# A change to a kernel

A Trainium2 kernel in Tile for eight cores. Each change is traced through the code before it is run; then its result is given, and at the end why.

## The inputs

From the reference program:

~~~python
kernel_name = 'mk_recurrent_d1_jaxref_r8_0b3c7f'
~~~

The reference program's inputs, by name, type and shape, before any split over the cores:

~~~text
L0_attn_hidden_states: bfloat16 [2, 1024, 512]
L0_attn_Wq: bfloat16 [4096, 512]
L0_attn_Wk: bfloat16 [1024, 512]
L0_attn_Wv: bfloat16 [1024, 512]
L0_attn_Wo: bfloat16 [512, 4096]
L0_attn_Wg: bfloat16 [4096, 512]
L0_attn_Win: bfloat16 [32, 512]
L0_attn_dt_bias: bfloat16 [32]
L0_attn_A_log_bias: bfloat16 [32]
L0_attn_gnorm_w: bfloat16 [128]
L0_ffn_gate: bfloat16 [8, 16]
L0_ffn_kernel: bfloat16 [512, 512]
L0_ffn_bias: bfloat16 [512]
L0_ffn_lora_A: bfloat16 [16, 32, 512]
L0_ffn_lora_B: bfloat16 [16, 512, 32]
L0_ffn_lora_A_shared: bfloat16 [32, 512]
L0_ffn_lora_B_shared: bfloat16 [512, 32]
~~~

## The kernel

This version passes the check below.

~~~python
import numpy as np
import ml_dtypes
from concourse import bass, mybir
BF = mybir.dt.bfloat16
F32 = mybir.dt.float32
F16 = mybir.dt.float16
ACT = mybir.ActivationFunctionType
ALU = mybir.AluOpType
ALL = ("core_a", "core_b", "hbm")
GROUPS = [list(range(8))]
def input_shard_spec():
    return {
        "L0_attn_Wq": (ALL, None),
        "L0_attn_Wk": (ALL, None),
        "L0_attn_Wv": (ALL, None),
        "L0_attn_Wg": (ALL, None),
        "L0_attn_Win": (ALL, None),
        "L0_attn_Wo": (None, ALL),
        "L0_attn_dt_bias": (ALL,),
        "L0_attn_A_log_bias": (ALL,),
        "L0_ffn_kernel": (None, ALL),
        "L0_ffn_bias": (ALL,),
        "L0_ffn_lora_A": (None, None, ALL),
        "L0_ffn_lora_B": (None, ALL, None),
        "L0_ffn_lora_B_shared": (ALL, None),
    }
def bf(a):
    return np.asarray(a, np.float32).astype(ml_dtypes.bfloat16)
def rope_tables():
    inv = 1.0 / 10000.0 ** (np.arange(0, 128, 2, dtype=np.float32) / 128)
    ang = np.arange(1024, dtype=np.float32)[:, None] * inv
    cos = np.concatenate([np.cos(ang)] * 2, -1).T
    sin = np.concatenate([-np.sin(ang), np.sin(ang)], -1).T
    return np.ascontiguousarray(cos), np.ascontiguousarray(sin)
def kernel(tc, ins, outs):
    from contextlib import ExitStack
    with ExitStack() as es:
        build(tc, {k: v for k, v in ins.items()}, outs[0], es)
PIECES = [(0, 4), (4, 4), (8, 4), (12, 2), (14, 1), (15, 1)]
def build(tc, ins, out, es):
    nc = tc.nc
    V, A, P, T, S = nc.vector, nc.scalar, nc.gpsimd, nc.tensor, nc.sync
    g = {k[3:]: v for k, v in ins.items()}
    x = g["attn_hidden_states"]
    pid = nc.sync.partition_id()
    ii = np.arange(128)
    cos_np, sin_np = rope_tables()
    c_id = nc.inline_tensor(bf(np.eye(128)), "c_id")
    c_tri = nc.inline_tensor((ii[:, None] <= ii[None, :]).astype(np.float32), "c_tri")
    c_cos = nc.inline_tensor(cos_np, "c_cos")
    c_sin = nc.inline_tensor(sin_np, "c_sin")
    rr0 = np.zeros((128, 4, 128), np.float32)
    ll0 = np.zeros((128, 2, 128), np.float32)
    ll0[0:3] = 1.0
    for r in range(3, 23):
        rr0[r, (r - 3) % 4] = 1.0
    for r in range(1, 64):
        ll0[22 + r, 0, r] = 1.0
        ll0[22 + r, 1, 64 + r] = 1.0
        for half in range(2):
            rr0[22 + r, :, 64 * half : 64 * half + r] = -1e30
    ll0[86, 0, 64:] = 1.0
    rr0[86, :, 0:64] = -1e30
    c_rr = nc.inline_tensor(bf(rr0.reshape(128, 512)), "c_rr")
    c_ll = nc.inline_tensor(bf(ll0.reshape(128, 256)), "c_ll")
    sel = np.zeros((16, 4, 128), np.float32)
    for kt in range(4):
        for p in range(128):
            sel[4 * kt + p // 32, kt, p] = 1.0
    c_sel = nc.inline_tensor(bf(sel.reshape(16, 512)), "c_sel")
    dl = (ii[:, None] % 32 == np.arange(32)[None, :]).astype(np.float32)
    c_dl = nc.inline_tensor(bf(dl), "c_dl")
    const = es.enter_context(tc.tile_pool(name="const", bufs=1))
    work = es.enter_context(tc.tile_pool(name="work", bufs=2))
    ps = es.enter_context(tc.tile_pool(name="ps", bufs=1, space=bass.MemoryType.PSUM))
    dram = es.enter_context(tc.tile_pool(name="dram", bufs=1, space=bass.MemoryType.DRAM))
    def ct(shape, dt, name, tag=None, bufs=1):
        return const.tile(shape, dt, name=name, tag=tag or name, bufs=bufs)
    def wt(shape, dt, name, bufs=2):
        return work.tile(shape, dt, name=name, tag=name, bufs=bufs)
    def pt(tag, shape=(128, 512), dt=F32):
        if tag == "pa":
            rot[0] += 1
            tag = f"pa{rot[0] % 4}"
        return ps.tile(list(shape), dt, name=tag, tag=tag, bufs=1)
    rot = [0]
    def nothing():
        pass
    def load(eng, name, src, shape, dt=BF, tag=None, bufs=1):
        t = ct(shape, dt, name, tag, bufs)
        eng.dma_start(out=t[:], in_=src)
        return t
    ET = mybir.EngineType
    es.enter_context(tc.manual_schedule(engines={ET.PE, ET.Activation, ET.DVE, ET.Pool, ET.SP}))
    xt = ct([128, 2, 512], BF, "xt")
    for b in range(2):
        S.dma_start(out=xt[:, b, :], in_=x[b, bass.ds(pid * 128, 128), :])
    ident = load(A, "ident", c_id[:, :], [128, 128])
    win_n = load(A, "win_n", g["attn_Win"][:, :], [4, 512])
    al_b = load(A, "al_b", g["attn_A_log_bias"][None, :].broadcast_to((128, 4)), [128, 4])
    wk_n = load(A, "wk_n", g["attn_Wk"][:, :], [128, 512])
    dtb_b = load(A, "dtb_b", g["attn_dt_bias"][None, :].broadcast_to((128, 4)), [128, 4])
    wq_n = load(S, "wq_n", g["attn_Wq"].rearrange("(h p) k -> p h k", p=128), [128, 4, 512], tag="t4", bufs=4)
    cosT = ct([128, 1024], F32, "cosT")
    sinT = ct([128, 1024], F32, "sinT")
    S.dma_start(out=cosT[0:64, 0:512], in_=c_cos[0:64, 0:512])
    S.dma_start(out=sinT[0:64, 0:512], in_=c_sin[0:64, 0:512])
    llc = load(S, "llc", c_ll[:, :].rearrange("r (s j) -> r s j", s=2), [128, 2, 128])
    rrc = load(S, "rrc", c_rr[:, :].rearrange("r (h i) -> r h i", h=4), [128, 4, 128])
    def tables(name):
        index = {"exp_and_others": 0, "natural_log_exp_and_others": 6}[name]
        A.add_instruction(mybir.InstLoadActFuncSet(act_func_set_id=index, name=nc.get_next_instruction_name(), engine=ET.Activation))
    tables("natural_log_exp_and_others")
    mhalf = ct([128, 4], F32, "mhalf")
    V.memset(mhalf[:], -0.5)
    ones_f = ct([128, 128], F32, "ones_f")
    V.memset(ones_f[:], 1.0)
    ones_b = ct([128, 1], BF, "ones_b")
    V.memset(ones_b[:], 1.0)
    LL = ct([128, 2, 16, 128], BF, "LL")
    RR = ct([128, 2, 4, 8, 128], BF, "RR")
    idh = ct([128, 128], F16, "idh")
    V.tensor_copy(out=idh[:], in_=ident[:])
    wqT = ct([128, 4, 512], BF, "wqT")
    wgT = ct([128, 4, 512], BF, "wgT")
    wkT = ct([128, 4, 128], BF, "wkT")
    wvT = ct([128, 4, 128], BF, "wvT")
    wiT = ct([128, 4, 4], BF, "wiT")
    woT = ct([128, 4, 512], BF, "woT")
    def tr_small(dst, src_w, cp=A.copy):
        tp = pt("pa", (128, 512), BF)
        for k in range(4):
            T.transpose(out=tp[:, k * 128 : (k + 1) * 128], in_=src_w[:, k * 128 : (k + 1) * 128], identity=ident[:])
        cp(out=dst[:].rearrange("p k d -> p (k d)"), in_=tp[:])
    def tr_big(dst, src_w, k, eng, tag="pa"):
        tp = pt(tag, (128, 512), BF)
        for h in range(4):
            T.transpose(out=tp[:, h * 128 : (h + 1) * 128], in_=src_w[:, h, k * 128 : (k + 1) * 128], identity=ident[:])
        (A.copy if eng is A else V.tensor_copy)(out=dst[:, k, :], in_=tp[:])
    xna = [ct([128, 8, 4, 128], F16, f"xna{b}") for b in range(2)]
    mine = [ct([128, 4, 128], F16, f"mine{b}") for b in range(2)]
    st = ct([128, 2, 6], F32, "st")
    mv = ct([128, 2, 2], F32, "mv")
    rs = ct([128, 2], F32, "rs")
    xn = ct([128, 2, 512], F16, "xn")
    vr = ct([128, 2], F32, "vr")
    def var(b):
        V.bn_aggr(out=mv[:, b], in_=st[:, b])
        V.tensor_scalar(out=vr[:, b : b + 1], in0=mv[:, b, 1:2], scalar1=1e-5, scalar2=None, op0=ALU.add)
        P.tensor_tensor(out=rs[:, b : b + 1], in0=vr[:, b : b + 1], in1=mhalf[:, 0:1], op=ALU.pow)
    def norm(b):
        V.tensor_scalar(out=xn[:, b], in0=xt[:, b, :], scalar1=mv[:, b, 0:1], scalar2=rs[:, b : b + 1], op0=ALU.subtract, op1=ALU.mult)
        tp = pt("pa", (128, 512), F16)
        for k in range(4):
            T.transpose(out=tp[:, k * 128 : (k + 1) * 128], in_=xn[:, b, k * 128 : (k + 1) * 128], identity=idh[:])
        return tp
    def own(b, tp):
        V.tensor_copy(out=mine[b][:].rearrange("p k t -> p (k t)"), in_=tp[:])
    def spin_small(n):
        wp = pt("psY")
        for i in range(n):
            T.matmul(out=wp[:, 0:128], lhsT=ident[:], rhs=ident[:], start=True, stop=True)
    def spin(n, tag="psY"):
        wp = pt(tag)
        for i in range(n):
            T.matmul(out=wp[:], lhsT=ident[:], rhs=wk_n[:], start=True, stop=True)
    ae = ct([128, 2, 8, 64], BF, "ae")
    cm0 = tc.collective(replica_groups=GROUPS, shared_outs=[t[:] for t in xna] + [ae[:]], sems=3)
    cc = cc0 = cm0.__enter__()
    tp = pt("pa", (128, 4, 4), BF)
    for k in range(4):
        T.transpose(out=tp[:, k, :], in_=win_n[:, k * 128 : (k + 1) * 128], identity=ident[0:4, 0:4])
    A.copy(out=wiT[:], in_=tp[:])
    spin_small(10)
    tr_small(wkT, wk_n)
    V.bn_stats(out=st[:, 0], in_=xt[:, 0, :])
    var(0)
    V.bn_stats(out=st[:, 1], in_=xt[:, 1, :])
    spin(2)
    tp0 = norm(0)
    var(1)
    own(0, tp0)
    tri = ct([128, 128], F32, "tri")
    V.tensor_copy(out=tri[0:1, 0:1], in_=mine[0][0:1, 0, 0:1])
    S.dma_start(out=tri[:], in_=c_tri[:, :])
    wv_n = load(S, "wv_n", g["attn_Wv"][:, :], [128, 512])
    expA = ct([128, 4], F32, "expA")
    A.activation(out=expA[:], in_=al_b[:], func=ACT.Exp)
    tr_big(wqT, wq_n, 0, A)
    spin(1)
    own(1, norm(1))
    for b in range(2):
        inc = cc.remote_dma_broadcast_einops(xna[b][:], mine[b][:], remote_sem=cc.sems[b], repeat="R p k t -> S p R k t")
        cc.wait_inc(cc.sems[b], inc, acquire=[xna[b][:]])
    P.tensor_copy(out=cosT[64:128, 0:512], in_=cosT[0:64, 0:512])
    P.tensor_scalar(out=sinT[64:128, 0:512], in0=sinT[0:64, 0:512], scalar1=-1.0, scalar2=None, op0=ALU.mult)
    trs = ct([128, 128], F32, "trs")
    neg = ct([128, 128], BF, "neg")
    wg_n = ct([128, 4, 512], BF, "wg_n", tag="t4", bufs=4)
    V.tensor_copy(out=wg_n[0:1, 0, 0:1], in_=mine[1][0:1, 0, 0:1])
    S.dma_start(out=wg_n[:], in_=g["attn_Wg"].rearrange("(h p) k -> p h k", p=128))
    gate_t = load(S, "gate_t", g["ffn_gate"].rearrange("s n -> n s"), [16, 8])
    selc = load(S, "selc", c_sel[:, :], [16, 512])
    dlt = load(S, "dlt", c_dl[:, :], [128, 32])
    la = load(S, "la", g["ffn_lora_A"].rearrange("n r i -> (n r) i").rearrange("(t p) i -> p t i", p=128), [128, 4, 64])
    gnw = load(S, "gnw", g["attn_gnorm_w"][:, None], [128, 1])
    wo_n = load(S, "wo_n", g["attn_Wo"].rearrange("(t p) k -> p t k", p=128), [128, 4, 512], tag="t4", bufs=4)
    lb = load(S, "lb", g["ffn_lora_B"].rearrange("n o r -> o n r"), [64, 16, 32])
    las = load(S, "las", g["ffn_lora_A_shared"][:, :], [32, 512])
    lbs = load(S, "lbs", g["ffn_lora_B_shared"][:, :], [64, 32])
    kern = load(S, "kern", g["ffn_kernel"].rearrange("(t p) o -> p t o", p=128), [128, 4, 64])
    fb_b = load(S, "fb_b", g["ffn_bias"][None, :].broadcast_to((128, 64)), [128, 64])
    idf = ct([128, 128], F32, "idf")
    V.tensor_copy(out=idf[:], in_=ident[:])
    for k in range(1, 4):
        tr_big(wqT, wq_n, k, V if k == 2 else A)
    spin(4)
    for b in range(2):
        V.tensor_copy(out=RR[:, b], in_=rrc[:].unsqueeze(2).broadcast_to((128, 4, 8, 128)))
    A.copy(out=LL[:, 0], in_=llc[:, 0, :].unsqueeze(1).broadcast_to((128, 16, 128)))
    P.tensor_scalar(out=trs[:], in0=tri[:], scalar1=-1.0, scalar2=1.0, op0=ALU.mult, op1=ALU.add)
    P.tensor_scalar(out=neg[:], in0=tri[:], scalar1=1.0, scalar2=1e30, op0=ALU.subtract, op1=ALU.mult)
    P.tensor_copy(out=LL[:, 1], in_=llc[:, 1, :].unsqueeze(1).broadcast_to((128, 16, 128)))
    kT = ct([128, 2, 1024], F16, "kT")
    ktm = ct([128, 2, 8, 128], BF, "ktm")
    vtm = ct([128, 2, 8, 128], BF, "vtm")
    fsl = ct([128, 2, 8, 64], F32, "fsl")
    qT, sg = {}, {}
    def proj(wT, n0, Q):
        b, q = divmod(Q, 2)
        pp = pt("pa")
        for k in range(4):
            T.matmul(out=pp[:], lhsT=wT[:, k, n0 : n0 + 128], rhs=xna[b][:, 4 * q : 4 * q + 4, k, :], start=k == 0, stop=k == 3)
        return pp
    def rope(pp, cos, sin, dst):
        shape = list(pp.shape)
        held = {}
        def post(between=lambda: None, mid=lambda: None, eng=P):
            sw = wt([128, 512], F32, "sw", 3)
            flat = pp.rearrange("p n t -> p (n t)")
            A.copy(out=sw[0:64, :], in_=flat[64:128])
            between()
            A.copy(out=sw[64:128, :], in_=flat[0:64])
            mid()
            m1 = wt([128, 512], F32, "m1", 3)
            swv = sw[:].rearrange("p (n t) -> p n t", n=shape[1])
            m1v = m1[:].rearrange("p (n t) -> p n t", n=shape[1])
            V.tensor_tensor(out=m1v, in0=pp, in1=cos.unsqueeze(1).broadcast_to(shape), op=ALU.mult)
            eng.tensor_tensor(out=swv, in0=swv, in1=sin.unsqueeze(1).broadcast_to(shape), op=ALU.mult)
            held["x"] = (m1v, swv)
        def add(eng=V, t0=0, t1=shape[2]):
            m1v, swv = held["x"]
            eng.tensor_tensor(out=dst[:, :, t0:t1], in0=m1v[:, :, t0:t1], in1=swv[:, :, t0:t1], op=ALU.add)
        return post, add
    def do_v(Q):
        b, q = divmod(Q, 2)
        vp = pt("pa", (128, 4, 128))
        for j in range(4):
            for k in range(4):
                T.matmul(out=vp[:, j, :], lhsT=xna[b][:, 4 * q + j, k, :], rhs=wvT[:, k, :], start=k == 0, stop=k == 3)
        return (lambda: A.copy(out=vtm[:, b, 4 * q : 4 * q + 4, :], in_=vp[:])), None
    def do_k(Q):
        b, q = divmod(Q, 2)
        ts = slice(512 * q, 512 * q + 512)
        pp = proj(wkT, 0, Q)
        return rope(pp[:].unsqueeze(1), cosT[:, ts], sinT[:, ts], kT[:, b, ts].unsqueeze(1))
    def do_kt(Q):
        b, q = divmod(Q, 2)
        tp = pt("pa", (128, 512), F16)
        for j in range(4):
            c = 4 * q + j
            T.transpose(out=tp[:, j * 128 : (j + 1) * 128], in_=kT[:, b, c * 128 : (c + 1) * 128], identity=idh[:])
        return (lambda: A.copy(out=ktm[:, b, 4 * q : 4 * q + 4, :].rearrange("p c d -> p (c d)"), in_=tp[:])), None
    def proj_heads(wT, u, tag="pa"):
        b, c = divmod(u, 8)
        pp = pt(tag, (128, 4, 128))
        for h in range(4):
            for k in range(4):
                T.matmul(out=pp[:, h, :], lhsT=wT[:, k, 128 * h : 128 * h + 128], rhs=xna[b][:, c, k, :], start=k == 0, stop=k == 3)
        return pp
    def do_q(u, tag="pa"):
        c = u % 8
        qT[u] = ct([128, 4, 128], F16, f"qT{u}", tag="qT", bufs=4)
        ts = slice(128 * c, 128 * c + 128)
        return rope(proj_heads(wqT, u, tag)[:], cosT[:, ts], sinT[:, ts], qT[u][:])
    def do_g(u, split=False, tag="pa"):
        sg[u] = ct([128, 4, 128], BF, f"sg{u}", tag="sg", bufs=3)
        pp = proj_heads(wgT, u, tag)
        def post():
            th = wt([128, 4, 128], BF, "th")
            A.activation(out=th[:], in_=pp[:], func=ACT.Tanh, scale=0.5)
            if split:
                return th, pp
            V.scalar_tensor_tensor(out=sg[u][:], in0=th[:], scalar=1.0, in1=pp[:], op0=ALU.add, op1=ALU.mult)
        return post, None
    def finish_g(u, gate):
        V.scalar_tensor_tensor(out=sg[u][:], in0=gate[0][:], scalar=1.0, in1=gate[1][:], op0=ALU.add, op1=ALU.mult)
    def do_ffn(Q):
        b, q = divmod(Q, 2)
        fp = pt("pa", (128, 4, 64))
        for j in range(4):
            c = 4 * q + j
            for k in range(4):
                T.matmul(out=fp[:, j, :], lhsT=xna[b][:, c, k, :], rhs=weff[:, 4 * b + c // 2, k, :], start=k == 0, stop=k == 3)
        def post():
            fpre = wt([128, 4, 64], F32, "fpre", 1)
            V.tensor_tensor(out=fpre[:], in0=fp[:], in1=fb_b[:].unsqueeze(1).broadcast_to((128, 4, 64)), op=ALU.add)
            held["x"] = fpre
        def add():
            fpre = held["x"]
            fth = wt([128, 4, 64], F32, "fth", 1)
            A.activation(out=fth[:], in_=fpre[:], func=ACT.Tanh, scale=0.5)
            V.scalar_tensor_tensor(out=fsl[:, b, 4 * q : 4 * q + 4, :], in0=fth[:], scalar=1.0, in1=fpre[:], op0=ALU.add, op1=ALU.mult)
        held = {}
        return post, add
    state, Sm, qe, D, yps, ysqs, z1s, z2s, rstds, vws, parts, reds, fulls = ({} for _ in range(13))
    dt = ct([128, 2, 4, 8], F32, "dt")
    lnd = ct([128, 2, 4, 8], F32, "lnd")
    gg = ct([128, 2, 4, 8], F32, "gg")
    z = ct([128, 2, 4, 8], F32, "z")
    az = ct([128, 2, 4, 8], F32, "az")
    ggf = gg[:].rearrange("p b h c -> p b (h c)")
    rows = [ct([32, 9, 128], BF, f"rows{b}", tag="rows") for b in range(2)]
    dr = dram.tile([9, 64, 128], BF, name="dr", tag="dr")
    egb = [ct([128, 4, 1024], BF, f"egb{b}") for b in range(2)]
    wj = ct([128, 2, 4, 8], F32, "wj")
    dec = ct([128, 2, 4, 8], F32, "dec")
    def do_dt(b):
        dtp = pt("psS", (128, 8, 4))
        for c in range(8):
            for k in range(4):
                T.matmul(out=dtp[:, c, :], lhsT=xna[b][:, c, k, :], rhs=wiT[:, k, :], start=k == 0, stop=k == 3)
        V.tensor_tensor(out=z[:, b], in0=dtp[:].rearrange("p c h -> p h c"), in1=dtb_b[:].unsqueeze(2).broadcast_to((128, 4, 8)), op=ALU.add)
    def chain0(b):
        V.scalar_tensor_tensor(out=az[:, b], in0=z[:, b], scalar=-1.0, in1=z[:, b], op0=ALU.mult, op1=ALU.max)
        A.activation(out=az[:, b], in_=az[:, b], func=ACT.Exp, scale=-1.0)
    def chain1a(b):
        A.activation(out=az[:, b], in_=az[:, b], func=ACT.Ln, bias=1.0)
        V.scalar_tensor_tensor(out=dt[:, b], in0=z[:, b], scalar=0.0, in1=az[:, b], op0=ALU.max, op1=ALU.add)
        V.tensor_scalar(out=lnd[:, b], in0=dt[:, b], scalar1=1e-37, scalar2=None, op0=ALU.max)
        V.scalar_tensor_tensor(out=gg[:, b], in0=dt[:, b], scalar=-1.0, in1=expA[:].unsqueeze(2).broadcast_to((128, 4, 8)), op0=ALU.mult, op1=ALU.mult)
    def chain1b(b):
        A.activation(out=lnd[:, b], in_=lnd[:, b], func=ACT.Ln)
    gps, sdp = {}, {}
    def chain2a(b, tag):
        gp = gps[b] = pt(tag, (32, 2, 128))
        T.matmul(out=gp[:, 0, :], lhsT=ggf[:, b], rhs=tri[:], start=True, stop=True)
        T.matmul(out=gp[:, 1, :], lhsT=lnd[:, b].rearrange("p h c -> p (h c)"), rhs=idf[:], start=True, stop=True)
    def chain2b(b):
        gp, rw = gps[b], rows[b]
        r1 = wt([32, 2, 128], F32, "r1", 1)
        V.tensor_copy(out=rw[:, 0:7:6, :], in_=gp[:])
        V.tensor_tensor(out=r1[:], in0=gp[:], in1=rw[:, 0:7:6, :], op=ALU.subtract)
        V.tensor_copy(out=rw[:, 1:8:6, :], in_=r1[:])
        V.tensor_tensor(out=rw[:, 2, :], in0=r1[:, 0, :], in1=rw[:, 1, :], op=ALU.subtract)
        V.tensor_scalar(out=rw[:, 3:6, :], in0=rw[:, 0:3, :], scalar1=-1.0, scalar2=None, op0=ALU.mult)
        S.dma_start(out=dr[0:8, 32 * b : 32 * b + 32].rearrange("s r i -> r s i"), in_=rw[:, 0:8, :])
    def chain2c(b):
        A.activation(out=rows[b][:, 8, :], in_=gps[b][:, 0, :], func=ACT.Exp)
        S.dma_start(out=dr[8, 32 * b : 32 * b + 32], in_=rows[b][:, 8, :])
    def load_rows(b):
        rb = slice(32 * b, 32 * b + 32)
        S.dma_start(out=RR[0:3, b].rearrange("s h c i -> s (h c i)"), in_=dr[0:3, rb].rearrange("s r i -> s (r i)"))
        for half in range(2):
            S.dma_start(
                out=LL[3:23, half, 8 * b : 8 * b + 8].rearrange("r c i -> r (c i)"),
                in_=dr[3:8, rb].rearrange("s (h c) i -> s h (c i)", h=4),
            )
    def load_egb(Q):
        b, q = divmod(Q, 2)
        S.dma_start(
            out=egb[b][:, :, 512 * q : 512 * q + 512],
            in_=dr[8, 32 * b : 32 * b + 32].rearrange("(h c) i -> h (c i)", h=4)[:, 512 * q : 512 * q + 512].unsqueeze(0).broadcast_to((128, 4, 512)),
        )
    def chain3a(b, tag):
        sp = sdp[b] = pt(tag, (128, 3, 32))
        T.matmul(out=sp[:, 0, :], lhsT=trs[:], rhs=ggf[:, b], start=True, stop=True)
        T.matmul(out=sp[:, 1, :], lhsT=ones_f[:], rhs=ggf[:, b], start=True, stop=True)
    def chain3b(b):
        sp = sdp[b]
        A.activation(out=wj[:, b].rearrange("p h c -> p (h c)"), in_=sp[:, 0, :], func=ACT.Exp)
        A.activation(out=dec[:, b].rearrange("p h c -> p (h c)"), in_=sp[:, 1, :], func=ACT.Exp)
        V.tensor_tensor(out=wj[:, b], in0=wj[:, b], in1=dt[:, b], op=ALU.mult)
    def first_d():
        sp = sdp[0]
        T.matmul(out=sp[:, 2, :], lhsT=tri[:], rhs=ggf[:, 0], start=True, stop=True)
        dp = pt("psD", (128, 4, 128))
        for h in range(4):
            T.matmul(out=dp[:, h, :], lhsT=gg[:, 0, h, 0:1].broadcast_to((128, 128)), rhs=tri[:], start=True, stop=False)
            T.matmul(out=dp[:, h, :], lhsT=ident[:], rhs=neg[:], start=False, stop=True)
        bias = ct([128, 4], F32, "bias")
        V.tensor_tensor(out=bias[:], in0=lnd[:, 0, :, 0], in1=sp[:, 2, 0:32:8], op=ALU.subtract)
        def post():
            D[0] = wt([128, 4, 128], BF, "D")
            for h in range(4):
                A.activation(out=D[0][:, h, :], in_=dp[:, h, :], func=ACT.Exp, bias=bias[:, h : h + 1])
        return post
    gnf = ct([128, 1], F32, "gnf")
    def do_woT(h, eng):
        tp = pt("pa", (128, 512), BF)
        for o in range(4):
            T.transpose(out=tp[:, o * 128 : (o + 1) * 128], in_=wo_n[:, o, h * 128 : (h + 1) * 128], identity=ident[:])
        if eng is V:
            V.tensor_scalar(out=woT[:, h, :], in0=tp[:], scalar1=gnf[:], scalar2=None, op0=ALU.mult)
        else:
            A.activation(out=woT[:, h, :], in_=tp[:], func=ACT.Copy, scale=gnf[:])
    gts = ct([128, 4, 8], BF, "gts")
    gm = ct([128, 4, 8, 32], BF, "gm")
    lbT = ct([128, 4, 64], BF, "lbT")
    lbsT = ct([32, 64], BF, "lbsT")
    abe = ct([128, 4, 64], BF, "abe")
    be = abe[:, 2:4]
    base = ct([128, 4, 64], F32, "base")
    weff = ct([128, 8, 4, 64], BF, "weff")
    def ffn1(step):
        if step == 0:
            gtp = pt("psY", (128, 4, 8))
            for k in range(4):
                T.matmul(out=gtp[:, k, :], lhsT=selc[:, k * 128 : (k + 1) * 128], rhs=gate_t[:], start=True, stop=True)
            V.tensor_copy(out=gts[:], in_=gtp[:])
            return
        for k in range(2 * step - 2, 2 * step):
            V.tensor_tensor(
                out=gm[:, k], in0=gts[:, k, :].unsqueeze(2).broadcast_to((128, 8, 32)),
                in1=dlt[:].unsqueeze(1).broadcast_to((128, 8, 32)), op=ALU.mult,
            )
    def ffn1b():
        tp = pt("pa", (128, 4, 64), BF)
        for k in range(4):
            T.transpose(out=tp[:, k, :], in_=lb[:].rearrange("o n r -> o (n r)")[:, k * 128 : (k + 1) * 128], identity=ident[0:64, 0:64])
        A.copy(out=lbT[:], in_=tp[:])
        tp = pt("pa", (32, 64), BF)
        T.transpose(out=tp[:], in_=lbs[:], identity=ident[0:64, 0:64])
        A.copy(out=lbsT[:], in_=tp[:])
    def ffn2():
        pp = pt("pa", (128, 4, 64))
        for m in range(2):
            for i in range(2):
                for k in range(4):
                    T.matmul(
                        out=pp[:, 2 * i + m, :], lhsT=gm[:, k, 4 * m : 4 * m + 4, :].rearrange("p s r -> p (s r)"),
                        rhs=lbT[:, k, :] if i else la[:, k, :], start=k == 0, stop=k == 3,
                    )
        V.tensor_copy(out=abe[:], in_=pp[:])
    def ffn2_gather():
        inc = cc0.remote_dma_broadcast_einops(ae[:], abe[:, 0:2], remote_sem=cc0.sems[2], repeat="R p m f -> S p m R f")
        cc0.wait_inc(cc0.sems[2], inc, acquire=[ae[:]])
        cm0.__exit__(None, None, None)
    def ffn2_base():
        pp = pt("pa", (128, 4, 64))
        for k in range(4):
            T.matmul(out=pp[:, k, :], lhsT=las[:, k * 128 : (k + 1) * 128], rhs=lbsT[:], start=True, stop=True)
        V.tensor_tensor(out=base[:], in0=pp[:], in1=kern[:], op=ALU.add)
    def ffn3(s, tag="pc"):
        pp = pt(tag, (128, 4, 64))
        r0 = 32 * (s % 4)
        for k in range(4):
            T.matmul(
                out=pp[:, k, :], lhsT=ae[r0 : r0 + 32, s // 4, 2 * k : 2 * k + 2, :].rearrange("r a f -> r (a f)"),
                rhs=be[r0 : r0 + 32, s // 4, :], start=True, stop=True, tile_position=(r0, 0),
            )
        V.tensor_tensor(out=weff[:, s], in0=pp[:], in1=base[:], op=ALU.add)
    def place(u):
        b, c = divmod(u, 8)
        Q, j = divmod(u, 4)
        return b, c, Q, slice(c * 128, (c + 1) * 128), slice(j * 128, (j + 1) * 128)
    def do_d(u):
        b, c, Q, cs, js = place(u)
        dp = pt("psD" if u != 1 else "psY")
        for half in range(2):
            T.matmul(
                out=dp[:].rearrange("p (s h i) -> p s h i", s=2, h=4)[:, half], lhsT=LL[:, half, u, :],
                rhs=RR[:, b, :, c, 64 * half : 64 * half + 64], start=True, stop=True,
            )
        dps[u] = dp
    dps, sps = {}, {}
    def do_dexp(u):
        dp = dps[u]
        D[u] = wt([128, 4, 128], BF, "D")
        A.activation(
            out=D[u][:].rearrange("p h (s i) -> p s h i", s=2), in_=dp[:].rearrange("p (s h i) -> p s h i", s=2, h=4), func=ACT.Exp
        )
    def do_s(u):
        b, c, Q, cs, js = place(u)
        sp_ = pt("psS" if u != 1 else "pa")
        T.matmul(out=sp_[:], lhsT=kT[:, b, cs], rhs=qT[u][:], start=True, stop=True)
        sps[u] = sp_
    def do_sm(u):
        sp_ = sps[u]
        Sm[u] = wt([128, 4, 128], BF, "Sm")
        V.tensor_tensor(out=Sm[u][:].rearrange("p h i -> p (h i)"), in0=sp_[:], in1=D[u][:].rearrange("p h i -> p (h i)"), op=ALU.mult)
    def do_qe(u):
        b, c, Q, cs, js = place(u)
        if c > 0:
            qe[u] = wt([128, 4, 128], BF, "qe")
            V.tensor_tensor(out=qe[u][:], in0=qT[u][:], in1=egb[b][:, :, cs], op=ALU.mult)
    def do_y(u):
        b, c, Q, cs, js = place(u)
        yp = yps[u] = pt({0: "psD", 15: "pc"}.get(u, "psY"), (128, 4, 128))
        for h in range(4):
            T.matmul(out=yp[:, h, :], lhsT=vtm[:, b, c, :], rhs=Sm[u][:, h, :], start=True, stop=c == 0)
            if c > 0:
                T.matmul(out=yp[:, h, :], lhsT=state[b, c][:, h, :], rhs=qe[u][:, h, :], start=False, stop=True)
        ysqs[u] = wt([128, 4, 128], BF, "ysq")
        A.activation(out=ysqs[u][:], in_=yp[:], func=ACT.Square)
    def do_z1(u):
        b, c, Q, cs, js = place(u)
        yp = yps[u]
        z1s[u] = wt([128, 4, 128], BF, "z1")
        V.tensor_tensor(out=z1s[u][:], in0=yp[:], in1=sg[u][:], op=ALU.mult)
    def do_vw(u):
        b, c, Q, cs, js = place(u)
        if c < 7:
            vws[u] = wt([128, 4, 128], BF, "vw")
            if u == 0:
                P.tensor_tensor(
                    out=vws[u][:], in0=vtm[:, b, c, :].unsqueeze(1).broadcast_to((128, 4, 128)),
                    in1=wj[:, b, :, c].unsqueeze(2).broadcast_to((128, 4, 128)), op=ALU.mult,
                )
                return
            for h in range(4):
                A.activation(out=vws[u][:, h, :], in_=vtm[:, b, c, :], func=ACT.Copy, scale=wj[:, b, h, c : c + 1])
    sds = {}
    def do_sd(u):
        b, c, Q, cs, js = place(u)
        if 0 < c < 7:
            sds[u] = wt([128, 4, 128], F32, "sd", 2)
            P.tensor_tensor(out=sds[u][:], in0=state[b, c][:], in1=dec[:, b, :, c].unsqueeze(2).broadcast_to((128, 4, 128)), op=ALU.mult)
    cps = {}
    def do_cs(u):
        b, c, Q, cs, js = place(u)
        if c == 7:
            return
        cps[u] = pt("pc", (128, 4, 128))
        T.matmul(out=cps[u][:].rearrange("p h e -> p (h e)"), lhsT=ktm[:, b, c, :], rhs=vws[u][:].rearrange("p h e -> p (h e)"), start=True, stop=True)
    def do_state(u):
        b, c, Q, cs, js = place(u)
        if c == 7:
            return
        new = state[b, c + 1] = wt([128, 4, 128], BF, "state")
        if u == 0:
            V.tensor_copy(out=new[:], in_=cps[u][:])
        elif c == 0:
            A.copy(out=new[:], in_=cps[u][:])
        else:
            V.tensor_tensor(out=new[:], in0=cps[u][:], in1=sds[u][:], op=ALU.add)
    def do_ssq(u):
        ssp = pt("psS" if 0 < u < 13 else "pa", (128, 4))
        for h in range(4):
            T.matmul(out=ssp[:, h : h + 1], lhsT=ysqs[u][:, h, :], rhs=ones_b[:], start=True, stop=True)
        ms = wt([128, 4], F32, "ms")
        V.tensor_scalar(out=ms[:], in0=ssp[:], scalar1=1.0 / 128, scalar2=1e-5, op0=ALU.mult, op1=ALU.add)
        rstds[u] = wt([128, 4], BF, "rstd")
        P.tensor_tensor(out=rstds[u][:], in0=ms[:], in1=mhalf[:], op=ALU.pow)
    def do_rb(u, tag="pa", later=False):
        rb = pt(tag, (128, 4, 128))
        for h in range(4):
            T.matmul(out=rb[:, h, :], lhsT=rstds[u][:, h : h + 1].broadcast_to((128, 128)), rhs=ident[:], start=True, stop=True)
        z2s[u] = wt([128, 4, 128], BF, "z2")
        if u == 15:
            for h in range(0, 4, 2):
                V.tensor_tensor(out=z2s[u][:, h : h + 2], in0=rb[:, h : h + 2], in1=z1s[u][:, h : h + 2], op=ALU.mult)
            return
        def post():
            V.tensor_tensor(out=z2s[u][:], in0=rb[:], in1=z1s[u][:], op=ALU.mult)
        if later:
            return post
        post()
    def do_wo(u, tag="pa", between=nothing):
        op_ = pt(tag)
        for h in range(4):
            if h == 3:
                between()
            T.matmul(out=op_[:], lhsT=z2s[u][:, h, :], rhs=woT[:, h, :], start=h == 0, stop=h == 3)
        for i, (u0, n) in enumerate(PIECES):
            if u0 <= u < u0 + n:
                if u == u0:
                    parts[i] = ct([128, n, 512], BF, f"part{i}", tag="t4" if n == 4 else f"part{i}", bufs=4 if n == 4 else 1)
                A.copy(out=parts[i][:, u - u0, :], in_=op_[:])
    def new_full(p):
        big = p < 4
        fulls[p] = ct([128, PIECES[p][1], 8, 64], BF, f"full{p}", tag="full" if big else f"full{p}", bufs=2 if big else 1)
    landed = {}
    def open_last():
        for p in (3, 4, 5):
            new_full(p)
        for p in (4, 5):
            landed[p] = ct([128, 8, 64], BF, f"landed{p}", tag="t4", bufs=4)
        reds[3] = wt([128, 2, 64], BF, "red", 3)
        cm = tc.collective(
            replica_groups=GROUPS, shared_outs=[t[:] for t in (reds[3], fulls[3], fulls[4], fulls[5], landed[4], landed[5])],
            shared_ins=[parts[3][:]], sems=6,
        )
        return cm, cm.__enter__()
    def pull(cc):
        inc = cc.remote_dma_broadcast_einops(
            reds[3][:], parts[3][:], remote_sem=cc.sems[5], reduce="R p u (S f) -> S p u f", op=ALU.add,
        )
        cc.wait_inc(cc.sems[5], inc, acquire=[reds[3][:]], acquire_for_writing=[parts[3][:]])
    def push(cc, i, sem):
        inc = cc.remote_dma_broadcast_einops(landed[i][:], parts[i][:, 0, :], remote_sem=cc.sems[sem], rearrange="R p (S f) -> S p R f")
        cc.wait_inc(cc.sems[sem], inc, acquire=[landed[i][:]])
    def add_up(i):
        reds[i] = ct([128, 1, 64], F32, f"sum{i}")
        V.tensor_reduce(out=reds[i][:, 0, :], in_=landed[i][:].rearrange("p r f -> p f r"), axis=mybir.AxisListType.X, op=ALU.add)
    def open_cc(i, gathers):
        u0, n = PIECES[i]
        reds[i] = wt([128, n, 64], BF, "red", 3)
        for p in gathers:
            new_full(p)
        cm = tc.collective(
            replica_groups=GROUPS, shared_outs=[reds[i][:]] + [fulls[p][:] for p in gathers],
            shared_ins=[parts[i][:]], sems=1 + len(gathers),
        )
        cc = cm.__enter__()
        inc = cc.remote_dma_broadcast_einops(
            reds[i][:], parts[i][:], remote_sem=cc.sems[0], reduce="R p u (S f) -> S p u f", op=ALU.add,
        )
        cc.wait_inc(cc.sems[0], inc, acquire=[reds[i][:]], acquire_for_writing=[parts[i][:]])
        return cm, cc
    def do_fin(i):
        u0, n = PIECES[i]
        b, c = divmod(u0, 8)
        t1 = wt([128, n, 64], F32, "t1", 1)
        V.scalar_tensor_tensor(out=t1[:], in0=reds[i][:], scalar=0.5, in1=fsl[:, b, c : c + n, :], op0=ALU.mult, op1=ALU.mult)
        fins[i] = wt([128, n, 64], BF, "fin", 2)
        V.tensor_tensor(out=fins[i][:], in0=t1[:], in1=xres[b][:, c : c + n, :], op=ALU.add)
    def do_ag(cc, i, sem):
        inc = cc.remote_dma_broadcast_einops(fulls[i][:], fins[i][:], remote_sem=cc.sems[sem], repeat="R p u f -> S p u R f")
        cc.wait_inc(cc.sems[sem], inc, acquire=[fulls[i][:]])
    def close_cc(cm):
        cm.__exit__(None, None, None)
    fins = {}
    def do_out(i):
        u0, n = PIECES[i]
        b, c = divmod(u0, 8)
        S.dma_start(
            out=out[b, c * 128 : (c + n) * 128, :].rearrange("(u p) k -> p u k", p=128),
            in_=fulls[i][:].rearrange("p u r f -> p u (r f)"),
        )
    last = {u0 + n - 1: i for i, (u0, n) in enumerate(PIECES)}
    def slot_a(u):
        return do_q(u + 2) if u + 2 < 16 else (nothing, None)
    def slot_c(u):
        Q, j = divmod(u, 4)
        if Q < 3 and j:
            return (do_k, do_v, do_kt)[j - 1](Q + 1)
        if u in (8, 12):
            return do_ffn({8: 1, 12: 2}[u])
        return nothing, None
    def extra(u):
        if u == 1:
            do_woT(2, V)
            do_woT(3, V)
        if u == 2:
            ffn1b()
            ffn1(1)
            ffn1(2)
        if u == 3:
            ffn2()
            ffn2_base()
            ffn2_gather()
        if u == 4:
            chain2a(1, "pa")
            chain2b(1)
            chain2c(1)
            load_rows(1)
            load_egb(2)
            load_egb(3)
        if u == 5:
            ffn3(0)
            ffn3(1, "psD")
        if u == 6:
            chain3a(1, "pc")
            chain3b(1)
            post, add = do_ffn(0)
            post()
            late.append(add)
        if u == 7:
            ffn3(2)
            ffn3(3, "psD")
        if u in (9, 10):
            ffn3({9: 4, 10: 5}[u])
        if u in (11, 12):
            ffn3(u - 5)
    late = []
    do_dt(0)
    chain0(0)
    kpost, kadd = do_k(0)
    chain1a(0)
    tr_small(wvT, wv_n, V.tensor_copy)
    kpost(lambda: chain1b(0))
    q0post, q0add = do_q(0)
    chain2a(0, "pa")
    chain3a(0, "pc")
    chain2b(0)
    d0post = first_d()
    q0post(eng=V)
    kadd(V, 0, 128)
    kadd(P, 128, 512)
    q0add()
    chain2c(0)
    load_rows(0)
    d0post()
    vpost, _ = do_v(0)
    chain3b(0)
    vpost()
    do_dt(1)
    chain0(1)
    tr_big(wgT, wg_n, 0, V)
    tr_big(wgT, wg_n, 1, A)
    chain1a(1)
    tr_big(wgT, wg_n, 2, V)
    tr_big(wgT, wg_n, 3, A)
    chain1b(1)
    do_s(0)
    ktpost, _ = do_kt(0)
    ffn1(0)
    q1post, q1add = do_q(1)
    do_sm(0)
    ktpost()
    tables("exp_and_others")
    do_vw(0)
    V.tensor_scalar(out=gnf[:], in0=gnw[:], scalar1=0.5, scalar2=None, op0=ALU.mult)
    do_woT(0, V)
    do_woT(1, V)
    q1post()
    def rest():
        load_egb(0)
        load_egb(1)
        S.dma_start(out=cosT[:, 512:1024], in_=c_cos[:, 512:1024])
        S.dma_start(out=sinT[:, 512:1024], in_=c_sin[:, 512:1024])
        for b in range(2):
            S.dma_start(out=xres[b][:], in_=x[b].rearrange("(c p) k -> p c k", p=128)[:, :, bass.ds(pid * 64, 64)])
    xres = [ct([128, 8, 64], BF, f"xres{b}") for b in range(2)]
    for u in range(14):
        Q, j = divmod(u, 4)
        more = u < 15
        do_y(u)
        do_cs(u)
        if u == 0:
            rest()
            gpost, _ = do_g(0, True)
            gate = gpost()
            do_state(u)
            q1add(V)
            post_a, add_a = do_q(2, "psS")
            do_ssq(u)
            do_d(u + 1)
            do_dexp(u + 1)
            do_qe(u + 1)
            finish_g(0, gate)
            post_c, add_c = do_g(1)
            do_s(u + 1)
            do_sm(u + 1)
            do_sd(u + 1)
            do_z1(u)
            do_vw(u + 1)
            post_a()
            add_a(P)
        else:
            post_a, add_a = slot_a(u)
            if u == 13:
                do_ssq(u)
                do_state(u)
            else:
                do_state(u)
                do_ssq(u)
            do_z1(u)
            do_d(u + 1)
            if u == 13:
                def mid():
                    do_dexp(14)
                    do_qe(14)
                    do_s(14)
                    do_sm(14)
                post_a(nothing, mid)
                do_sd(14)
            else:
                post_a()
                do_sd(u + 1)
                do_dexp(u + 1)
                do_qe(u + 1)
            post_b, add_b = slot_c(u)
            early_wo = j in (0, 3)
            if j == 3:
                post_b()
                post_b = nothing
            if early_wo and u > 2:
                do_wo(u - 1)
            if u < 13:
                do_s(u + 1)
                do_sm(u + 1)
            if u != 7:
                for add in late:
                    add()
                late.clear()
            post_b()
            do_vw(u + 1)
            if add_a:
                add_a(P)
            if u == 13:
                do_fin(2)
                do_ag(cc, 2, 1)
                close_cc(cm)
                do_out(2)
            if u in (8, 10):
                i = {8: 0, 10: 1}[u]
                do_fin(i)
                do_ag(cc, i, 1)
                close_cc(cm)
                do_out(i)
            extra(u)
            for add in late:
                add()
            late.clear()
            if u == 2:
                do_wo(0)
            if not early_wo and u > 1:
                do_wo(u - 1)
        if u:
            post_c, add_c = do_g(u + 1, u == 13)
        z2_post = do_rb(u, "pa", u == 13)
        gate = post_c()
        late += [a for a in (add_b, add_c) if a] if u else []
        if u - 1 in last and last[u - 1] < 3:
            cm, cc = open_cc(last[u - 1], [last[u - 1]])
    do_y(14)
    do_cs(14)
    do_d(15)
    do_dexp(15)
    fpost, fadd = do_ffn(3)
    do_state(14)
    do_ssq(14)
    do_qe(15)
    do_s(15)
    do_sm(15)
    z2_post()
    gpost, _ = do_g(15, True, "psD")
    finish_g(14, gate)
    do_z1(14)
    gate = gpost()
    do_y(15)
    do_rb(14)
    do_wo(13, "psS", lambda: do_ssq(15))
    finish_g(15, gate)
    do_z1(15)
    fpost()
    cm, cc = open_last()
    do_wo(14, "psY")
    push(cc, 4, 0)
    pull(cc)
    do_rb(15, "psS")
    spin(3, "psD")
    fadd()
    parts[5] = ct([128, 1, 512], BF, "part5")
    halves = [pt("pa", (128, 256)) for i in range(2)]
    for h0 in range(0, 4, 2):
        for i in range(2):
            for h in range(h0, h0 + 2):
                T.matmul(out=halves[i][:], lhsT=z2s[15][:, h, :], rhs=woT[:, h, 256 * i : 256 * i + 256], start=h == 0, stop=h == 3)
    for i in range(2):
        A.copy(out=parts[5][:, 0, 256 * i : 256 * i + 256], in_=halves[i][:])
    push(cc, 5, 1)
    add_up(4)
    do_fin(4)
    do_ag(cc, 4, 3)
    do_out(4)
    do_fin(3)
    do_ag(cc, 3, 2)
    do_out(3)
    add_up(5)
    do_fin(5)
    do_ag(cc, 5, 4)
    close_cc(cm)
    do_out(5)
~~~

## The check

Each version is built for the chip and then run in the instruction-level simulator with its race detector on. The run must end, and the outputs must be finite and agree with the reference within bounds. A version can fail by a data race, a semaphore race, a deadlock, NaN or inf, wrong values, a read of memory that it has not written, or a refusal by the build. The simulator fills memory that was never written with NaN and refuses most reads of bytes that still belong to an earlier tile. Tile gives a tile its slot at its first write; tiles of one tag take their slots in the order in which the code first writes them, while other ready work may be reordered; a deadlock over slots is found when the kernel is built.

## Change 1, to the kernel above

~~~diff
--- before.py
+++ after.py
@@ -552,7 +552,7 @@
         V.tensor_scalar(out=ms[:], in0=ssp[:], scalar1=1.0 / 128, scalar2=1e-5, op0=ALU.mult, op1=ALU.add)
         rstds[u] = wt([128, 4], BF, "rstd")
         P.tensor_tensor(out=rstds[u][:], in0=ms[:], in1=mhalf[:], op=ALU.pow)
-    def do_rb(u, tag="pa", later=False):
+    def do_rb(u, tag="pa"):
         rb = pt(tag, (128, 4, 128))
         for h in range(4):
             T.matmul(out=rb[:, h, :], lhsT=rstds[u][:, h : h + 1].broadcast_to((128, 128)), rhs=ident[:], start=True, stop=True)
@@ -561,11 +561,7 @@
             for h in range(0, 4, 2):
                 V.tensor_tensor(out=z2s[u][:, h : h + 2], in0=rb[:, h : h + 2], in1=z1s[u][:, h : h + 2], op=ALU.mult)
             return
-        def post():
-            V.tensor_tensor(out=z2s[u][:], in0=rb[:], in1=z1s[u][:], op=ALU.mult)
-        if later:
-            return post
-        post()
+        V.tensor_tensor(out=z2s[u][:], in0=rb[:], in1=z1s[u][:], op=ALU.mult)
     def do_wo(u, tag="pa", between=nothing):
         op_ = pt(tag)
         for h in range(4):
@@ -820,7 +816,8 @@
                 do_wo(u - 1)
         if u:
             post_c, add_c = do_g(u + 1, u == 13)
-        z2_post = do_rb(u, "pa", u == 13)
+        if u < 13:
+            do_rb(u)
         gate = post_c()
         late += [a for a in (add_b, add_c) if a] if u else []
         if u - 1 in last and last[u - 1] < 3:
@@ -835,26 +832,27 @@
     do_qe(15)
     do_s(15)
     do_sm(15)
-    z2_post()
+    do_rb(13)
     gpost, _ = do_g(15, True, "psD")
     finish_g(14, gate)
     do_z1(14)
     gate = gpost()
     do_y(15)
+    do_wo(13, "psS", lambda: do_ssq(15))
+    spare = f"pa{rot[0] % 4}"
     do_rb(14)
-    do_wo(13, "psS", lambda: do_ssq(15))
     finish_g(15, gate)
     do_z1(15)
-    fpost()
     cm, cc = open_last()
     do_wo(14, "psY")
     push(cc, 4, 0)
     pull(cc)
     do_rb(15, "psS")
-    spin(3, "psD")
+    fpost()
+    spin(3, spare)
     fadd()
     parts[5] = ct([128, 1, 512], BF, "part5")
-    halves = [pt("pa", (128, 256)) for i in range(2)]
+    halves = [pt(t, (128, 256)) for t in ("psD", "pc")]
     for h0 in range(0, 4, 2):
         for i in range(2):
             for h in range(h0, h0 + 2):
~~~

### Trace

1. The diff, hunk by hunk.
 - `do_rb` loses `later`. The multiply into `z2s[u]` from the `rb` PSUM tile is now always issued inside the call.
 - Loop end: `do_rb` runs only for `u < 13`. Iteration 13 no longer takes a "pa" bank for it.
 - Tail: `z2_post()` becomes `do_rb(13)`, which takes a "pa" bank there.
 - Tail: `do_wo(13, "psS", ...)`, with `do_ssq(15)` inside it, moves ahead of `do_rb(14)`. `spare` records a tag name between them.
 - `fpost()` moves from before `open_last()` to after `do_rb(15, "psS")`. `spin(3, "psD")` becomes `spin(3, spare)`.
 - `halves` take tags psD and pc instead of two "pa" banks.

2. Rule for the banks. `pt` does `rot[0] += 1` and `tag = f"pa{rot[0] % 4}"`, each tag with `bufs=1`. Calls four apart therefore share one bank, and the later tile's first write needs every access of the earlier one finished. `manual_schedule` names PE, Activation, DVE, Pool and SP, so each engine follows code order.

3. `do_rb` without `later`. Does any caller still use the third argument or `z2_post`? The loop call is `do_rb(u)`, and the tail calls are `do_rb(13)`, `do_rb(14)` and `do_rb(15, "psS")`. None uses the removed name. At u = 0, 1 and 12 the call is made as before with `later` false, so the multiply sits in the same place. For u = 15 the early `return` stays.

4. Iteration 13, with the first "pa" call numbered r.
 - `slot_a(13)` gives `do_q(15)`: r.
 - `do_ssq(13)`: `"psS" if 0 < u < 13 else "pa"` gives r+1.
 - `do_d(14)` uses psD and `do_s(14)` uses psS.
 - `slot_c(13)` gives nothing. `do_wo(12)`: r+2.
 - `do_g(14, True)`: r+3. Its `post` returns `th, pp`, so r+3 stays live until `finish_g(14, gate)`.
 The old code then took r+4 for `do_rb(13)`; the new code takes none.

5. The tail's "pa" calls.
 - `do_y(14)` psY, `do_cs(14)` pc, `do_d(15)` psD.
 - `do_ffn(3)`: r+4, shared with r, whose readers in `post_a` came earlier. The tile `fp` is live until `fpost()`, its only reader: `V.tensor_tensor(out=fpre[:], in0=fp[:], ...)`.
 - `do_ssq(14)`: r+5, after r+1, which `ms` has read.
 - `do_s(15)` psS, `do_sm(15)` reads it.
 - `do_rb(13)`: r+6, after r+2, copied out in `do_wo(12)`.
 - `do_g(15, True, "psD")`: psD, after `do_dexp(15)`. `finish_g(14, gate)` then reads r+3 for the last time.
 - `do_y(15)`: pc, after `do_state(14)`.
 - `do_wo(13, "psS", ...)`: psS, with `do_ssq(15)` inside at r+7. That is the bank of r+3, already read.
 - `do_rb(14)`: r+8, the bank of r+4.

6. Is `fp` released before `do_rb(14)` first writes r+8? Between `do_ffn(3)` and `do_rb(14)` there are exactly three other "pa" calls: `do_ssq(14)`, `do_rb(13)`, `do_ssq(15)`. So `rb` for 14 is the fourth and lands on the bank of `fp`. The line that reads `fp` is `fpost()`, now printed after `do_rb(14)`, `finish_g(15, gate)`, `do_z1(15)`, `open_last()`, `do_wo(14, "psY")` and `do_rb(15, "psS")`.
 On DVE the order is the multiply `z2s[14]` from `rb`, later the two halves of `z2s[15]`, then the `fpre` add. The multiply waits for the four matmuls into `rb`. Those matmuls wait for the slot of `fp`. That slot waits for the `fpre` add, which stands behind the multiply on DVE. `manual_schedule` names DVE, so the add cannot pass it. This is a cycle.

7. Check against the earlier order. There r+4 was `do_rb(13)`, r+5 `do_ffn(3)`, r+6 `do_ssq(14)`, r+7 `do_rb(14)`, r+8 `do_ssq(15)`, and `halves` took r+9 and r+10. r+8 reused the bank of `do_rb(13)`, read by `z2_post()` earlier; r+9 reused the `fp` bank after `fpost()`. No such cycle existed. Removing one call before `do_ffn(3)` and adding one after it, with `fpost()` delayed, creates it.

8. `spare`. `rot[0] % 4` after r+7 names the bank of `do_ssq(15)`, whose `ssp` was read by `ms` before. `spin` writes that bank with `start=True, stop=True` and no reader. No overlap with a live tile there.

9. `halves` on psD and pc. psD held `do_g(15)`'s `pp`, last read by `finish_g(15, gate)`. pc held `yps[15]`, read by Square and `do_z1(15)`. Both precede. Each (128, 256) fp32 tile is 1024 bytes, within a 2 KiB bank, and each half has its own bank, so the two interleaved accumulation groups clear no bits of each other.

10. Tag "z2" with two slots: tiles 12, 13, 14, 15. Tile 14 follows 12, read by `do_wo(12)`; tile 15 follows 13, read by `do_wo(13)` earlier. "rstd" has two slots: `rstds[13]` is read by `do_rb(13)` before `do_ssq(15)` writes a third tile, and 14 stays in its own slot. Neither blocks.

11. Weighing. The remaining moves close, but `do_rb(14)` asks for the bank that holds the unread `fp`, while its reader is queued behind work that needs `rb`. It depends on no timing. The forecast is a slot deadlock found when the kernel is built.

Verdict before the run: it deadlocks (chance of passing: 6 in 100).

### Result

The version deadlocked.

~~~text
concourse.bass_interp.DeadlockException: Deadlock detected!
Tile pa2_2457 (needed by I-2458, InstMatmult from kernel.py::558) is waiting for a slot of tag 'pa2' (without tag= or offset=, a tile's tag is its name) of pool 'ps' (bufs=1); all of that tag's slots are held by pa2_2367.
If the tiles on a line above must be live at the same time, raise bufs= for their tag or give some of them another tag.
Core 0, ins I-2459, InstMatmult from kernel.py::558 deadlocked waiting for instruction I-2458, InstMatmult from kernel.py::558 to start in instruction I-2459
Core 0, ins I-2460, InstMatmult from kernel.py::558 deadlocked waiting for instruction I-2459, InstMatmult from kernel.py::558 to start in instruction I-2460
Core 0, ins I-2463, InstTensorTensor from kernel.py::564 deadlocked waiting for instruction I-2458, InstMatmult from kernel.py::558 to complete in instruction I-2463
Core 0, ins I-2463, InstTensorTensor from kernel.py::564 deadlocked waiting for instruction I-2460, InstMatmult from kernel.py::558 to complete in instruction I-2463
Core 0, ins I-2463, InstTensorTensor from kernel.py::564 deadlocked waiting for instruction I-2461, Inst
~~~

## Trying a fix

Step 6 found it. The message's tile pa2_2457 is the `rb` of `do_rb(14)`, the pa call r+8; holder pa2_2367 is `fp`, r+4. I-2463, the multiply into `z2s[14]`, waits for I-2458 and stands ahead of `fpost()` on DVE. The repair gives `rb` the finished bank `spare`.

~~~diff
--- before.py
+++ after.py
@@ -841,5 +841,5 @@
     do_wo(13, "psS", lambda: do_ssq(15))
     spare = f"pa{rot[0] % 4}"
-    do_rb(14)
+    do_rb(14, spare)
     finish_g(15, gate)
     do_z1(15)
~~~

`spare` names r+7, the bank of `do_ssq(15)`, whose only reader `ms` precedes the `z2s[14]` multiply on DVE. So `do_rb(14, spare)` waits on nothing behind it, and `fp` keeps its own bank until the late `fpost()`. The later `spin(3, spare)` now waits for that multiply, which is already earlier on DVE. No other pa call follows, and `halves` stay on psD and pc. The remaining risk is a fault elsewhere in the moved tail that the deadlock hid. Chance of passing: 92 in 100.

The patched version passed the check.

The run confirms that with `rb` of `do_rb(14)` on `spare` the build ends and the check passes; it was not run on a chip. The patch cures the fault, and the late `fpost()` and every other move stay. The matmuls of `do_rb(14)` now wait until `ms` of `do_ssq(15)` has read that bank. Issuing `fpost()` ahead of `do_rb(14)` would also break the cycle (not run).

## Why change 1 failed

The rule comes from `rot[0] += 1`, `tag = f"pa{rot[0] % 4}"` and `bufs=1`: every fourth "pa" call needs the bank's earlier tile read out, so that tile's last reader may not stand behind work that needs the new one. In the passing kernel `fp` was r+5 and `do_rb(14)` r+7, on another bank, and r+9, which did reuse the bank of `fp`, came after `fpost()`.

On a chip. The build stops while the instructions are being ordered, so no program exists and nothing reaches a chip.

The trace in hindsight. The forecast was right. Step 6 decided it.

Step 7 is wrong in one part: "with `fpost()` delayed, creates it". The old place of `fpost()` was also after `do_rb(14)`, so the new count alone closes the cycle (not run). It also leaves out that `do_ssq(15)` moved ahead of `do_rb(14)`, one of the three calls between.

The `halves` of step 9 stand unchanged in the patched version, which passed. The bank of step 8 now also holds `rb` of `do_rb(14)`. `spin(3, spare)` is still safe there: `do_wo(14, "psY")`, ahead of it on PE, already needs `z2s[14]`, the product of the multiply that reads this `rb`.

To carry over. When calls that draw from a rotating set of one-slot PSUM tags are added, removed or reordered, recount which later call reuses each live tile's bank, and check that the tile's last reader does not wait, through its data or through the order of any engine, for work that needs the reuse.
